# A change to a kernel

A Trainium2 kernel in raw Bass for eight cores. Each change is traced through the code before it is run; then its result is given, and at the end why.

## The inputs

From the reference program:

~~~python
kernel_name = 'mk_seq_preln_d1_jaxref_r4_5c32e5'
_drawn_inputs = setup_inputs
def setup_inputs(seed: int=0):
    np.random.seed(seed)
    _w = jnp.asarray
    def _L0_attn_setup():
        import jax, jax.numpy as jnp
        import numpy as np
        B, T, D, C = (4, 2048, 256, 64)
        key = jax.random.key(seed)
        k1, k2, k3 = jax.random.split(key, 3)
        out = jax.random.normal(k1, (B, T, D), jnp.float32)
        W_write = jax.random.normal(k2, (D, D), jnp.float32) / np.float32(np.sqrt(D))
        W_read = jax.random.normal(k3, (D, D), jnp.float32) / np.float32(np.sqrt(D))
        decay = jnp.float32(4.6)
        log_alpha = jnp.log(jnp.float32(0.03))
        return {'out': out, 'W_write': W_write, 'W_read': W_read, 'decay': decay, 'log_alpha': log_alpha}
    _L0_attn_in = _L0_attn_setup()
    def _L0_ffn_setup():
        import jax, jax.numpy as jnp
        import numpy as np
        HID = 256
        INTER = 1024
        RDIM = 128
        HEADS = 4
        NUM_EXPERTS = 4096
        NUM_KEYS = 128
        TOPK = 8
        B, T = (2, 512)
        key = jax.random.key(seed)
        ks = jax.random.split(key, 8)
        s = lambda fan_in: 1.0 / np.sqrt(fan_in)
        return {'hidden_states': jax.random.normal(ks[0], (B, T, HID), jnp.float32), 'Wq': jax.random.normal(ks[1], (HEADS * RDIM, HID), jnp.float32) * s(HID), 'keys': jax.random.normal(ks[2], (HEADS, NUM_KEYS, 2, RDIM // 2), jnp.float32) * s(RDIM // 2), 'down_embed': jax.random.normal(ks[3], (NUM_EXPERTS, HID), jnp.float32) * 0.02, 'up_embed': jax.random.normal(ks[4], (NUM_EXPERTS, HID), jnp.float32) * 0.02, 'Wg': jax.random.normal(ks[5], (INTER, HID), jnp.float32) * s(HID), 'Wu': jax.random.normal(ks[6], (INTER, HID), jnp.float32) * s(HID), 'Wd': jax.random.normal(ks[7], (HID, INTER), jnp.float32) * s(INTER)}
    _L0_ffn_in = _L0_ffn_setup()
    _d = {'L0_attn_out': _L0_attn_in['out'], 'L0_attn_W_write': _L0_attn_in['W_write'], 'L0_attn_W_read': _L0_attn_in['W_read'], 'L0_attn_decay': _L0_attn_in['decay'], 'L0_attn_log_alpha': _L0_attn_in['log_alpha'], 'L0_ffn_Wq': _L0_ffn_in['Wq'], 'L0_ffn_keys': _L0_ffn_in['keys'], 'L0_ffn_down_embed': _L0_ffn_in['down_embed'], 'L0_ffn_up_embed': _L0_ffn_in['up_embed'], 'L0_ffn_Wg': _L0_ffn_in['Wg'], 'L0_ffn_Wu': _L0_ffn_in['Wu'], 'L0_ffn_Wd': _L0_ffn_in['Wd']}
    _x0 = _d['L0_attn_out']
    _d['L0_attn_out'] = jax.random.normal(jax.random.fold_in(jax.random.key(seed), 1), (8, 512, 256), dtype=_x0.dtype)
    del _x0
    return _d
def setup_inputs(seed=0):
    import zlib
    import numpy as np
    out = dict(_drawn_inputs(seed))
    spreads = {}
    factors = {'L0_ffn_Wq': 8.0, 'L0_ffn_keys': 8.0, 'L0_ffn_down_embed': 8.0, 'L0_ffn_up_embed': 8.0}
    for name, (base, spread) in spreads.items():
        noise = np.random.default_rng([zlib.crc32(name.encode()), seed]).standard_normal(out[name].shape)
        drawn = base * np.exp(spread * noise) if base else spread * noise
        out[name] = jnp.asarray(drawn.astype(out[name].dtype))
    for name, factor in factors.items():
        out[name] = (out[name] * factor).astype(out[name].dtype)
    return out
~~~

## The kernel

This version passes the check below. Parts that the changes do not touch are left out, as marked.

~~~python
from contextlib import ExitStack
import concourse.bass as bass
from concourse import mybir
ALU = mybir.AluOpType
ACT = mybir.ActivationFunctionType
F32, F16, BF16, I32, U32 = mybir.dt.float32, mybir.dt.float16, mybir.dt.bfloat16, mybir.dt.int32, mybir.dt.uint32
AX_X = mybir.AxisListType.X
NCORES = 8
P = 128
T, D = 512, 256
NQ = T // P
KC = D // P
INTER = 1024
NIC = INTER // P
# ... lines 15 to 17 left out
NI = NE // P
# ... lines 19 to 26 left out
NDOWN = NPIECE // 2
BLOCKS = NI // NDOWN
NCHUNK = 4
CHUNK = P // NCHUNK
# ... lines 31 to 33 left out
def dense_kernel(nc, x, wwrite, wreadT, scalars, wq, keys, down, up, wg, wu, wd,
                 ident_d, diffs_d, causal_d, iota_d, rank_d, umask_d, out):
    ctx = ExitStack()
    with ctx:
        def sbuf(name, cols, dt=F32):
            return ctx.enter_context(nc.sbuf_tensor(name, [P, cols], dt))
        sems = {}
        def sem(name):
            if name not in sems:
                sems[name] = ctx.enter_context(nc.semaphore(name))
            return sems[name]
# ... lines 45 to 47 left out
            def take(self, n, dt=F32):
                words = n if dt in (F32, I32, U32) else n // 2
                v = self.whole[:, self.at:self.at + words]
                self.at += words
                assert self.at <= self.whole.shape[1], self.at
                return v if dt == F32 else v.bitcast(dt)
        embs = sbuf("embs", NPIECE * PIECE)
        raw_emb = embs[:, :]
        parts = embs[:, :].bitcast(F16).rearrange("p (m s c) -> p m s c", m=NPIECE, s=2)
        def down_w(s, k, i):
            at = k * BLOCKS * P + (i % BLOCKS) * P
            return parts[:, i // BLOCKS, s, at:at + P]
        def up_w(s, i):
            at = (i % BLOCKS) * D
            return parts[:, NDOWN + i // BLOCKS, s, at:at + D]
# ... lines 63 to 72 left out
        zone = sbuf("zone", NI * T)
        silu_z = zone[:, :].rearrange("p (i t) -> p i t", i=NI)
        s = Region(zone)
        raw_gu = s.take(2 * KC * INTER)
        raw_wd = s.take(NIC * D)
# ... lines 78 to 85 left out
        h_s = s.take(2 * NIC * T, F16).rearrange("p (s c t) -> p s c t", s=2, c=NIC)
        wd_s = s.take(2 * NIC * D, F16).rearrange("p (s c d) -> p s c d", s=2, c=NIC)
        gate = s.take(2 * T).rearrange("p (n t) -> p n t", n=2)
        h32 = s.take(3 * T).rearrange("p (n t) -> p n t", n=3)
        one_hot = sbuf("one_hot", 6144)
# ... lines 91 to 101 left out
            return a_sb[:, n, :, at:at + NI]
        late = sbuf("late", 5 * KC * INTER // 2)
        wgu_s = late[:, 0:4 * KC * INTER // 2].bitcast(F16).rearrange("p (s g k n) -> p s g k n", s=2, g=2, k=KC)
        s = Region(late)
        g32 = s.take(2 * QUARTER * P)
        xperm = s.take(NCHUNK * D).rearrange("p (c d) -> p c d", c=NCHUNK)
        P_LATE = s.at
        p_late = [s.take(NI // 2 * QUARTER * NQ).rearrange("p (i t) -> p i t", i=NI // 2) for _ in range(4)]
        NSCALED = 3
        VECTOR_SCALED = 8
        scaled_sb = sbuf("scaled", NSCALED * PIECE)
# ... lines 113 to 119 stand in the diff
        p_late += [x1[:, 2 * n:2 * n + 2].rearrange("p q d -> p (q d)").rearrange("p (i t) -> p i t", i=NI // 2) for n in range(2)]
        top = s.take(2 * NQ * HEADS * TOPK).rearrange("p (g q h k) -> p g q h k", g=2, q=NQ, h=HEADS)
        topi = s.take(2 * NQ * HEADS * TOPK, U32).rearrange("p (g q h k) -> p g q h k", g=2, q=NQ, h=HEADS)
        comb = s.take(HEADS * 64).rearrange("p (h a b) -> p h a b", h=HEADS, a=TOPK)
        best = s.take(NQ * PICKS).rearrange("p (q h k) -> p q h k", q=NQ, h=HEADS)
        besti = s.take(NQ * PICKS, U32)
        rank_of = [s.take(NQ * PICKS, U32) for _ in range(2)]
        pick = [v.bitcast(F32) for v in rank_of]
        topf = s.take(2 * NQ * HEADS * TOPK).rearrange("p (g c r) -> p g c r", g=2, r=8)
        past = s.take(NQ * PICKS)
        esub = s.take(NQ * PICKS)
        esum = s.take(NQ * HEADS)
        table = s.take(3 * NQ * PICKS).rearrange("p (n c) -> p n c", n=3)
        tab16 = s.take(4 * P, F16).rearrange("p (n t) -> p n t", n=4)
        hit_i = s.take(BUILD * NI, F16).rearrange("p (g i) -> p g i", g=BUILD)
        hit_p = s.take(2 * BUILD * NI, F16).rearrange("p (s g i) -> p s g i", s=2, g=BUILD)
        stats = s.take(NQ * 6).rearrange("p (q n) -> p q n", q=NQ)
        mv = s.take(NQ * 2).rearrange("p (q n) -> p q n", q=NQ)
        half_var, std, r0, r1, step, shift = (s.take(NQ) for _ in range(6))
        ident = s.take(P)
        iota = s.take(P, F16)
        rank = s.take(TOPK)
# ... lines 142 to 147 stand in the diff
        PAIR = (0, 4, 6, 2)
        SCORE_BANK = (4, 5, 0, 1)
        FOLD_BANK = (6, 7, 0, 1)
        WARM_UP = 11
        ACT_FROM, ACT_MASKS = 5, 2
# ... lines 153 to 158 stand in the diff
        mx, mxr, pw, rp, ws = (10 * n for n in range(5))
        SIM_OUT, GATE_IN, H_SCALE, MLP_OUT, Z_IN0, Z_IN, PROB, EXP_OUT = range(50, 58)
        DEC, LA, NEG, POS, NAB, EXPN, LNN, LOGG, ALPHA, EPSILON = range(60, 70)
        SQUARES = 72
        UNUSED = 80
        def weight_parts(m):
            return (kf_s[:, m].rearrange("p k n -> p (k n)"), wgu_s[:, m, 0].rearrange("p k n -> p (k n)"),
# ... lines 166 to 171 stand in the diff
        EXP_AFTER = 3
        DOWN_PIECE_AFTER = (0, 2, 3, 7, 9, 11, 13)
        UP_SQUARES_AFTER = (7, 7, 9)
        KEEP_AFTER = (17, 18, 21, 22, 26, 27)
        EARLY = 6
        ITEMS = [(n // 4, n % 4, range(0, NI // 2)) for n in range(EARLY)]
        ITEMS += [(0, n, range(NI // 2 + h * NI // 4, NI // 2 + (h + 1) * NI // 4)) for h in range(2) for n in range(4)]
        ITEMS += [(1, n, range(0, NI)) for n in (2, 3)] + [(1, n, range(NI // 2, NI)) for n in (0, 1)]
        THIRD, LAST_CUT, WHOLE, ALL_WHOLE = EARLY, EARLY + 4, EARLY + 8, len(ITEMS)
        ITEMS += [(c, e, range(0, NI)) for c in range(2, NCHUNK) for e in range(4)]
        BUILD_AFTER = (ALL_WHOLE - 1, ALL_WHOLE + 1, ALL_WHOLE + 3)
# ... lines 183 to 200 left out
        def g_ready(engine, c, first):
            k = {0: 3, NI // 2: THIRD + 3, 3 * NI // 4: LAST_CUT + 3}[first] if c == 0 else ALL_WHOLE + 4 * c - 5
# ... lines 203 to 208 left out
        def _(sp):
            sp.dma_start(xin[:, 0:2], x.rearrange("(q t) d -> t q d", t=P)[:, 0:2]).then_inc(sem("x_in0"), 16)
            sp.dma_start(col(DEC, 2), scalars).then_inc(sem("scal_in"), 16)
            for dst, src in ((ident, ident_d), (ww_sb, wwrite.rearrange("(k p) d -> p k d", p=P)),
                             (wr_sb, wreadT.rearrange("(k p) d -> p k d", p=P))):
                sp.dma_start(dst, src).then_inc(sem("mat_in"), 16)
# ... lines 215 to 223 left out
            for dst, src in ((iota, iota_d), (rank, rank_d), (umask, umask_d)):
                sp.dma_start(dst, src).then_inc(sem("const_in"), 16)
# ... lines 226 to 229 left out
            sp.wait_ge(sem("gu_full"), NIC)
# ... lines 231 to 238 left out
        def _(pe):
            def three(dst, stat, mov, ks=KC):
                n = 0
                for k in range(ks):
                    for s, m in HALVES:
                        last = pe.matmul(dst, stat(s, k), mov(m, k), start=(n == 0), stop=(n == 3 * ks - 1))
                        n += 1
                return last
            pe.wait_ge(sem("warm"), 1)
            for _ in range(WARM_UP):
                pe.matmul(bank(3), warm[:, 0:P], warm[:, P:], start=True, stop=True)
            def fold_attention(ec):
                pe.wait_ge(sem("mat_in"), 48)
                for k in range(KC):
                    last = pe.matmul(bank(2)[:, ec * D:(ec + 1) * D], ww_sb[:, k, ec * P:(ec + 1) * P], wr_sb[:, k, :],
                                     start=(k == 0), stop=(k == KC - 1))
                last.then_inc(sem("wc_full"), 1)
            def fold_keys(dc):
                for n in range(2):
                    for g in range(4):
                        last = pe.matmul(bank(FOLD_BANK[2 * dc + n])[:, g * NK:(g + 1) * NK],
                                         wq_sb[:, 4 * n + g, dc * P:(dc + 1) * P], keys_sb[:, 4 * n + g, :], start=True, stop=True)
                    last.then_inc(sem("kf_full"), 1)
            def transposed(dst, src, half, done):
                for q in (2 * half, 2 * half + 1):
                    for kc in range(KC):
                        at = (2 * kc + q % 2) * P
                        last = pe.transpose(dst[:, at:at + P], src[:, q, kc * P:(kc + 1) * P], ident)
                last.then_inc(sem(done), 1)
            fold_attention(0)
            pe.wait_ge(sem("xhat_first"), 1)
            transposed(bank(0), xhat, 0, "t1_full")
            pe.wait_ge(sem("xhat_second"), 1)
            transposed(bank(1), xhat, 1, "t1_full")
# ... lines 273 to 275 left out
            for s in range(NQ):
                for k in range(KC):
                    last = pe.matmul(bank(SCORE_BANK[s])[:, 0:T - P * s], xT[:, k, s * P:(s + 1) * P], xT[:, k, 1 + s * P:1 + T],
# ... lines 279 to 281 left out
            for n in range(2):
                for q in (2 * n, 2 * n + 1):
                    for k in range(KC):
                        last = pe.matmul(bank(2 + n)[:, (q % 2) * D:(q % 2 + 1) * D], xT[:, k, 1 + q * P:1 + (q + 1) * P],
                                         wc[:, k, :], start=(k == 0), stop=(k == KC - 1))
                last.then_inc(sem("v_full"), 1)
            def reads(n):
                pe.wait_ge(sem("v_out"), n + 1)
                for q in (2 * n, 2 * n + 1):
                    pe.wait_ge(sem("att"), q + 1)
                    for s in range(q + 1):
# ... lines 293 to 298 stand in the diff
                transposed(bank(2 + half), x2n, half, "t2_full")
            def similarities(q, n):
                pe.wait_ge(sem("x2_hi"), q // 2 + 1)
                for s, m in HALVES:
                    if (s, m) == (1, 0):
                        pe.wait_ge(sem("x2_lo"), KC * (q // 2 + 1))
                    for k in range(KC):
                        last = pe.matmul(bank(PAIR[q] + n), x2s[:, s, k].rearrange("p (t q) -> p q t", q=NQ)[:, q],
                                         kf_s[:, m, k, n * 512:(n + 1) * 512], start=((s, m, k) == (0, 0, 0)),
# ... lines 308 to 313 stand in the diff
            pe.wait_ge(sem("att"), NQ)
            fold_keys(1)
            reads(1)
            second_transpose(0)
            pe.wait_ge(sem("kf_lo"), 2 * KC)
            similarities(0, 0)
# ... lines 320 to 328 stand in the diff
                if c < 4:
                    pe.wait_ge(sem("sim_out"), 2 * c + 2)
                else:
                    pe.wait_ge(sem("mlp_free"), c - 3)
                for g in range(2):
                    if c == 0:
                        pe.wait_ge(sem(("gate_lo", "up_lo")[g]), 1)
                    if c == NIC // 2:
                        pe.wait_ge(sem("up_lo"), 2)
                    last = three(bank(PAIR[c % 4] + g), lambda s, k: wgu_s[:, s, g, k, c * P:(c + 1) * P],
# ... lines 339 to 350 stand in the diff
                for n in (2 * half, 2 * half + 1):
                    last = three(bank(DOWN_BANK + half)[:, (n % 2) * D:(n % 2 + 1) * D], lambda s, c: h_s[:, s, c, n * P:(n + 1) * P],
                                 lambda s, c: wd_s[:, s, c, :], ks=NIC)
                last.then_inc(sem("down_full"), 1)
            def tables():
                pe.wait_ge(sem("indices"), 1)
                pe.wait_ge(sem("probs"), 1)
                for m in range(3):
                    last = pe.transpose(bank(TABLE_BANK)[:, m * P:(m + 1) * P], table[:, m, :], ident)
                last.then_inc(sem("tab_full"), 1)
            def scatter(n):
# ... lines 362 to 373 left out
                for t in range(QUARTER):
                    g = (n % 2) * QUARTER + t
                    for part in range(2):
                        last = pe.matmul(bank(4 + 2 * (n % 2) + t // 4)[:, (t % 4) * P:(t % 4 + 1) * P],
# ... lines 378 to 380 left out
            def up_proj(c, blocks):
                if blocks[0] == 0 or (c == 0 and blocks[0] >= NI // 2):
                    g_ready(pe, c, blocks[0])
                if blocks[0] == 0 and c >= 2:
                    pe.wait_ge(sem("fin"), c - 1)
                for i in blocks:
                    if c == 0 and i % BLOCKS == 0:
                        pe.wait_ge(sem("emb_lo"), NDOWN + i // BLOCKS + 1)
                    for m, w in HALVES:
                        last = pe.matmul(bank(UP_BANK[c % 2])[:, 0:D], g_s[:, c % 2, m, i, :], up_w(w, i),
                                         start=(i == 0 and (m, w) == HALVES[0]), stop=(i == NI - 1 and (m, w) == HALVES[-1]))
                if blocks[-1] == NI - 1:
# ... lines 393 to 398 stand in the diff
                    mlp_down(DOWN_AFTER.index(i))
                for n, at in enumerate(SCATTER_AFTER):
                    if i == at:
                        scatter(n)
            pe.wait_ge(sem("z_out"), NI - 1)
            scattered = len(SCATTER_AFTER)
            for n in range(NQUARTER):
                c, e = n // 4, n % 4
                up_proj(c, range(e * NI // 4, (e + 1) * NI // 4))
                for _ in range(SCATTERS_AFTER_UP[n] if n < len(SCATTERS_AFTER_UP) else 1):
                    if scattered < NQUARTER:
# ... lines 410 to 412 left out
        def _(act):
            def copy(dst, src, scale=1.0):
                return act.activation(dst, src, ACT.Copy, scale=scale)
# ... lines 416 to 421 left out
            def normalised(norm, n, dst, src, tiles, done):
                act.wait_ge(sem(norm + "_scale"), n + 1)
                for q in tiles:
                    last = act.activation(dst[:, q], src[:, q], ACT.Identity, bias=shift[:, q:q + 1], scale=r1[:, q:q + 1])
                last.then_inc(sem(done), 1)
# ... lines 427 to 439 left out
            act.activation(decay_tab, diffs, ACT.Exp, scale=col(LOGG)).then_inc(sem("decay_exp"), 1)
            def squares(n, src, into):
                if n >= 2:
                    act.wait_ge(sem("squares"), n)
                act.activation(squared[n][0:src.shape[0]], src, ACT.Square, accum_out=into).then_inc(sem("squares"), 1)
            act.wait_ge(sem("wc_full"), 2)
            copy(wc.rearrange("p k d -> p (k d)"), bank(2), col(ALPHA)).then_inc(sem("wc"), 1)
            act.wait_ge(sem("max_zero"), 1)
            act.wait_ge(sem("wq_in"), 16)
            squares(0, wq_sb.rearrange("p g d -> p (g d)"), col(mx + WQ)[0:HALF])
# ... lines 450 to 452 left out
            for n in range(2):
                act.wait_ge(sem("v_full"), n + 1)
                copy(v_sb[:, 2 * n:2 * n + 2].rearrange("p q d -> p (q d)"), bank(2 + n)).then_inc(sem("v_out"), 1)
            def kf_hi(n):
                act.wait_ge(sem("kf_full"), n + 1)
                copy(kf_s[:, 0, n // 2, n % 2 * 512:(n % 2 + 1) * 512], bank(FOLD_BANK[n]), col(ws + KF)).then_inc(sem("kf_hi"), 1)
            def x2_hi(half):
                act.wait_ge(sem("t2_full"), half + 1)
                copy(x2s[:, 0].rearrange("p k (t q) -> p k q t", q=NQ)[:, :, 2 * half:2 * half + 2],
                     bank(2 + half).rearrange("p (k q t) -> p k q t", k=KC, q=2), X_SCALE).then_inc(sem("x2_hi"), 1)
            act.wait_ge(sem("wd_in"), 16)
            squares(1, raw_wd, col(mx + WD_))
            def table_squares(n):
                act.wait_ge(sem(f"dn_in{n}" if n < 4 else f"upw_in{n - 4}"), 16)
                squares(2 + n, raw_emb[:, n * LOOK:(n + 1) * LOOK], col(SQUARES + n) if n else col(mx + DN0))
# ... lines 468 to 477 left out
            load_table(ACT.Silu, 3)
            normalised("ln2", 1, x2n, x1, (3,), "x2n_second")
            x2_hi(1)
            act.wait_ge(sem("w_scales"), 1)
            copy(gate_hi, raw_gu[:, 0:KC * INTER], col(ws + WG)).then_inc(sem("gate_hi"), 1)
            act.wait_ge(sem("up_scaled"), 1)
            copy(up_hi, raw_up).then_inc(sem("up_hi"), 1)
            def sim_out(q):
                for n in range(2):
                    act.wait_ge(sem("sim_full"), 2 * q + n + 1)
                    copy(sim[:, q, 4 * n:4 * n + 4].rearrange("p g k -> p (g k)"), bank(PAIR[q] + n),
                         col(SIM_OUT)).then_inc(sem("sim_out"), 1)
            def silu_gate(c):
                act.wait_ge(sem("gu_full"), c + 1)
                if c >= 2:
                    act.wait_ge(sem("mlp_free"), c - 1)
                act.activation(gate[:, c % 2], bank(PAIR[c % 4]), ACT.Silu, scale=col(GATE_IN)).then_inc(sem("gate"), 1)
            def h_hi(c):
                act.wait_ge(sem("mlp_free"), c + 1)
                copy(h_s[:, 0, c], h32[:, c % 3]).then_inc(sem("h_hi"), 1)
            def emb_hi(m):
                if m < VECTOR_SCALED:
                    act.wait_ge(sem("dn_scales"), 1 if m < 2 else 2)
                    if m >= NSCALED:
                        act.wait_ge(sem("emb_lo"), m - NSCALED + 1)
                    copy(scaled[:, m % NSCALED], raw_emb[:, m * PIECE:(m + 1) * PIECE], col(ws + (DN0 if m < 2 else DN))).then_inc(sem("dn_scaled"), 1)
                    act.wait_ge(sem("dn_scaled"), m + 1)
                else:
                    act.wait_ge(sem("scaled"), m - VECTOR_SCALED + 1)
# ... lines 507 to 513 stand in the diff
                    act.wait_ge(sem("perm_in"), 16 * NCHUNK * NQ)
                copy(p_late[n], bank(4 + 2 * (n % 2), 2).rearrange("p (t i) -> p i t", i=NI)[:, NI // 2:]).then_inc(sem("p_late"), 1)
            def g_hi(k):
                act.wait_ge(sem("g32"), k + 1)
                if k == 0:
                    act.wait_ge(sem("z_full"), NI // 2)
                if k == 4:
                    act.wait_ge(sem("z_full"), 3 * NI // 4)
                if k == WHOLE:
                    act.wait_ge(sem("z_full"), NI)
                if ITEMS[k][0] >= 2:
# ... lines 525 to 533 left out
            for c in range(1, NIC):
# ... lines 535 to 540 left out
            h_hi(NIC - 1)
# ... lines 542 to 544 left out
            for i in range(NI):
# ... lines 546 to 548 left out
                if i == TABLES_AFTER:
                    act.wait_ge(sem("tab_full"), 1)
                    copy(tab16[:, 0:2], bank(TABLE_BANK)[:, 0:2 * P].rearrange("p (n t) -> p n t", n=2)).then_inc(sem("tab_ij"), 1)
                    copy(tab16[:, 2], bank(TABLE_BANK)[:, 2 * P:3 * P], P_SCALE).then_inc(sem("tab_hi"), 1)
                if i in DOWN_PIECE_AFTER:
                    emb_hi(1 + DOWN_PIECE_AFTER.index(i))
                if i == EXP_AFTER:
                    act.wait_ge(sem("esub"), 1)
                    act.activation(esub, esub, ACT.Exp).then_inc(sem("exped"), 1)
                    load_table(ACT.Silu, 4)
# ... lines 559 to 578 left out
        def _(dve):
            def chained(name, between=()):
                count = [0]
                between = list(between)
                def link(ins):
                    count[0] += 1
                    ins.then_inc(sem(name), 1)
                    if between:
                        between.pop(0)()
                    dve.wait_ge(sem(name), count[0])
                return link
            def split(dst, src, scale, hi):
                return dve.scalar_tensor_tensor(dst, src, scale, hi, ALU.mult, ALU.subtract)
            def step_past():
                dve.sem_inc(sem("dve_steps"), 1)
            def moments(src, tiles):
                for q in tiles:
                    last = dve.bn_stats(stats[:, q], src[:, q])
                return last
            def norm_scale(norm, n, tiles, link, left):
# ... lines 599 to 603 left out
                dve.wait_ge(sem(norm + "_var"), n + 1)
                link(dve.tensor_scalar(half_var[:, part], mv[:, part, 1], EPS, -0.5, ALU.add, ALU.mult))
                dve.wait_ge(sem(norm + "_std"), n + 1)
                link(dve.reciprocal(r0[:, part], std[:, part]))
                link(dve.tensor_tensor(step[:, part], r0[:, part], r0[:, part], ALU.mult))
                link(dve.tensor_tensor(step[:, part], step[:, part], half_var[:, part], ALU.mult))
                link(dve.scalar_tensor_tensor(r1[:, part], step[:, part], 1.5, r0[:, part], ALU.add, ALU.mult))
                dve.scalar_tensor_tensor(shift[:, part], mv[:, part, 0], -1.0, r1[:, part], ALU.mult, ALU.mult).then_inc(sem(norm + "_scale"), 1)
            def normalise(dst, src, tiles, done):
                for q in tiles:
                    last = dve.tensor_scalar(dst[:, q], src[:, q], mv[:, q, 0:1], r1[:, q:q + 1], ALU.subtract, ALU.mult)
# ... lines 615 to 636 stand in the diff
                dve.scalar_tensor_tensor(col(LOGG), col(POS), -1.0, col(LNN), ALU.mult, ALU.subtract).then_inc(sem("log_gamma"), 1)
            dve.memset(warm, 0.0).then_inc(sem("warm"), 1)
# ... lines 639 to 644 stand in the diff
                if q % 2 == 0:
                    dve.wait_ge(sem(f"x_in{q // 2}"), 16)
                moments(xin, (q,)).then_inc(sem("ln1_stats"), 1)
            for q in range(NQ - 1):
                dve.wait_ge(sem("ln1_stats"), q + 1)
                aggregate(q)
            dve.wait_ge(sem("ln1_stats"), NQ)
            norm_scale("ln1", 0, range(NQ), chained("ln1_chain"), (3,))
            normalise(xhat, xin, (0, 1), "xhat_first")
            dve.wait_ge(sem("scal_in"), 16)
            dve.tensor_scalar(col(NEG), col(DEC), -1.0, None, ALU.mult).then_inc(sem("scal_chain"), 1)
# ... lines 656 to 658 left out
            for n in range(2):
                dve.wait_ge(sem("t1_full"), n + 1)
                dve.tensor_copy(xT[:, :, 1 + n * T // 2:1 + (n + 1) * T // 2],
                                bank(n).rearrange("p (k t) -> p k t", k=KC)).then_inc(sem("xT"), 1)
            def masked(s):
                dve.wait_ge(sem("s_full"), s + 1)
                dve.tensor_tensor(att[s], bank(SCORE_BANK[s])[:, 0:T - P * s], decay_tab[:, 0:T - P * s], ALU.mult).then_inc(sem("att"), 1)
            log_gamma()
            dve.wait_ge(sem("key_in"), 16)
            dve.wait_ge(sem("max_zero"), 1)
            dve.tensor_reduce(col(mx + KEY)[0:HALF], keys_sb.rearrange("p g k -> p (g k)"), AX_X, ALU.max, apply_absolute_value=True).then_inc(sem("key_max"), 1)
            dve.wait_ge(sem("gate_in"), 16)
            largest(mx + WG, raw_gu[:, 0:KC * INTER], "w_max")
# ... lines 672 to 678 stand in the diff
            dve.wait_ge(sem("kf_chain"), 1)
            dve.tensor_scalar(col(pw + WQ), col(mxr + WQ), 2.0 ** 64, 2.0 ** -48, ALU.mult, ALU.max).then_inc(sem("kf_chain"), 1)
            dve.wait_ge(sem("kf_chain"), 2)
            dve.tensor_scalar(col(pw + KEY), col(mxr + KEY), 2.0 ** -48, 2.0 * HALF, ALU.max, ALU.mult).then_inc(sem("kf_chain"), 1)
            dve.wait_ge(sem("kf_chain"), 4)
            dve.tensor_tensor(col(pw + KF), col(pw + WQ), col(pw + KEY), ALU.mult).then_inc(sem("kf_chain"), 1)
            dve.wait_ge(sem("kf_chain"), 5)
            dve.reciprocal(col(rp + KF), col(pw + KF)).then_inc(sem("kf_chain"), 1)
            dve.tensor_scalar(col(SIM_OUT), col(pw + KF), 1.0 / (X_SCALE * W_SCALE), None, ALU.mult).then_inc(sem("sim_scale"), 1)
            dve.wait_ge(sem("kf_chain"), 6)
            dve.tensor_scalar(col(ws + KF), col(rp + KF), W_SCALE, None, ALU.mult).then_inc(sem("kf_scales"), 1)
            dve.wait_ge(sem("up_in"), 16)
            largest(mx + WU, raw_gu[:, KC * INTER:], "w_max")
# ... lines 692 to 695 left out
            def kf_low(n):
                at = slice(n % 2 * 512, (n % 2 + 1) * 512)
                dve.wait_ge(sem("kf_hi"), n + 1)
                split(kf_s[:, 1, n // 2, at], bank(FOLD_BANK[n]), col(ws + KF), kf_s[:, 0, n // 2, at]).then_inc(sem("kf_lo"), 1)
            def x2_low(half):
                dve.wait_ge(sem("x2_hi"), half + 1)
                for k in range(KC):
                    hi, lo = (x2s[:, m, k].rearrange("p (t q) -> p q t", q=NQ)[:, 2 * half:2 * half + 2] for m in range(2))
                    split(lo, bank(2 + half)[:, 2 * k * P:2 * (k + 1) * P].rearrange("p (q t) -> p q t", q=2), X_SCALE,
                          hi).then_inc(sem("x2_lo"), 1)
            def down_step(n):
                def run():
                    if n:
# ... lines 709 to 715 stand in the diff
                dve.tensor_tensor(x1[:, 2 * n:2 * n + 2].rearrange("p q d -> p (q d)"), bank(4 + n),
                                  xin[:, 2 * n:2 * n + 2].rearrange("p q d -> p (q d)"), ALU.add).then_inc(sem("x1"), 1)
                dve.wait_ge(sem("x1"), n + 1)
            def second_norm(n):
                link = chained(f"ln2_chain{n}")
                link(moments(x1, (2 * n, 2 * n + 1)))
                norm_scale("ln2", n, (2 * n, 2 * n + 1), link, (2 * n, 2 * n + 1))
                normalise(x2n, x1, (2 * n,), "x2n_first")
            after_attention(0)
            second_norm(0)
            for m in (0, 2, 1, 3):
                kf_low(m)
            after_attention(1)
# ... lines 729 to 736 stand in the diff
            link(dve.tensor_scalar(col(Z_IN0), col(pw + DN0), 1.0 / (X_SCALE * W_SCALE), None, ALU.mult))
            dve.sem_inc(sem("w_scales"), 1)
            dve.sem_inc(sem("dn_scales"), 1)
            x2_low(1)
            raw_up = raw_gu[:, KC * INTER:]
            dve.tensor_scalar(raw_up, raw_up, col(ws + WU), None, ALU.mult).then_inc(sem("up_scaled"), 1)
            dve.tensor_scalar(raw_wd, raw_wd, col(ws + WD_), None, ALU.mult).then_inc(sem("down_scaled"), 1)
            def top8_halves(q):
                dve.wait_ge(sem("sim_out"), 2 * q + 2)
                if q:
                    dve.wait_ge(sem("topped"), q)
# ... lines 748 to 771 left out
            def hidden(c):
# ... lines 773 to 775 left out
                dve.scalar_tensor_tensor(h32[:, c % 3], bank(PAIR[c % 4] + 1), col(H_SCALE), gate[:, c % 2],
                                         ALU.mult, ALU.mult).then_inc(sem("mlp_free"), 1)
# ... lines 778 to 804 left out
            def softmax():
                link = chained("softmax_chain")
                dve.wait_ge(sem("exped"), 1)
                e3 = esub.rearrange("p (g k) -> p g k", k=8)
                link(dve.tensor_reduce(esum, e3, AX_X, ALU.add))
                link(dve.reciprocal(esum, esum))
                dve.tensor_tensor(table[:, 2, :].rearrange("p (g k) -> p g k", k=8), e3,
                                  esum.unsqueeze(2).to_broadcast([P, NQ * HEADS, 8]), ALU.mult).then_inc(sem("probs"), 1)
            def add_mlp(half):
                dve.wait_ge(sem("down_full"), half + 1)
                dve.wait_ge(sem("perm_in"), 16 * NCHUNK * NQ)
                for n in (2 * half, 2 * half + 1):
                    last = dve.scalar_tensor_tensor(xperm[:, n], bank(DOWN_BANK + half)[:, (n % 2) * D:(n % 2 + 1) * D], col(MLP_OUT),
# ... lines 818 to 841 left out
            def product(k):
# ... lines 843 to 850 left out
                if k == 0:
                    dve.wait_ge(sem("z_out"), NI // 2)
                if k == THIRD:
                    dve.wait_ge(sem("z_out"), 3 * NI // 4)
                if k == LAST_CUT:
                    dve.wait_ge(sem("z_out"), NI)
# ... lines 857 to 862 left out
                probs = (bank(4 + 2 * (n % 2), 2).rearrange("p (t i) -> p i t", i=NI)[:, here] if from_psum else
                         p_late[n][:, blocks[0] - NI // 2:blocks[-1] + 1 - NI // 2])
                dve.scalar_tensor_tensor(g_full(k), probs, col(PROB), silu_z[:, here, t0:t0 + QUARTER * NQ],
# ... lines 866 to 873 left out
            def emb_scaled(m):
                dve.wait_ge(sem("emb_lo"), m - NSCALED + 1)
                dve.tensor_scalar(scaled[:, m % NSCALED], raw_emb[:, m * PIECE:(m + 1) * PIECE], col(ws + UP), None,
                                  ALU.mult).then_inc(sem("scaled"), 1)
            def finish(c):
# ... lines 879 to 881 left out
                dve.scalar_tensor_tensor(xperm[:, c], bank(UP_BANK[c % 2])[:, 0:D], col(EXP_OUT), xperm[:, c],
                                         ALU.mult, ALU.add).then_inc(sem("fin"), 1)
            dve.wait_ge(sem("gate_hi"), 1)
            split(gate_lo, raw_gu[:, 0:KC * INTER], col(ws + WG), gate_hi).then_inc(sem("gate_lo"), 1)
# ... lines 886 to 892 left out
            hidden(2)
            top8_pairs(2)
            hidden(3)
            hidden(4)
            top8_halves(3)
            hidden(5)
            hidden(6)
            dve.wait_ge(sem("squares"), 6)
            dve.tensor_copy(col(SQUARES), col(mx + DN0)).then_inc(sem("first_quarter"), 1)
            dve.wait_ge(sem("first_quarter"), 1)
            dve.tensor_reduce(col(mx + DN), col(SQUARES, 4), AX_X, ALU.add).then_inc(sem("squared"), 1)
# ... lines 904 to 911 stand in the diff
            ranks()
            select()
            link = chained("w2_chain")
            link(dve.tensor_tensor(col(MLP_OUT), col(pw + WG), col(pw + WU), ALU.mult))
            link(dve.scalar_tensor_tensor(col(MLP_OUT), col(MLP_OUT), 8 / W_SCALE, col(pw + WD_), ALU.mult, ALU.mult))
            softmax()
            indices()
            dve.wait_ge(sem("upw_in3"), 16)
            largest(SQUARES + 7, raw_emb[:, (NDOWN * PIECE + 3 * LOOK):], "up_largest")
            dve.wait_ge(sem("tab_hi"), 1)
            split(tab16[:, 3], bank(TABLE_BANK)[:, 2 * P:3 * P], P_SCALE, tab16[:, 2]).then_inc(sem("tab_lo"), 1)
            build(0)
            add_mlp(0)
            add_mlp(1)
            build(1)
            dve.wait_ge(sem("up_largest"), 1)
            dve.tensor_tensor(col(SQUARES + 7), col(SQUARES + 7), col(SQUARES + 7), ALU.mult).then_inc(sem("up_largest"), 1)
            dve.wait_ge(sem("up_largest"), 2)
            dve.wait_ge(sem("squares"), 9)
# ... lines 931 to 938 stand in the diff
            product(0)
            emb_scaled(NDOWN + 1)
            product(1)
            emb_scaled(NDOWN + 2)
            g_lo(0)
            product(2)
            emb_scaled(NDOWN + 3)
            product(3)
            g_lo(1)
            emb_scaled(NDOWN + 4)
            build(3)
# ... lines 950 to 968 left out
                product(k)
                if k not in (LAST_CUT, ALL_WHOLE):
                    g_lo(k - 1)
                if k == ALL_WHOLE - 1:
                    g_lo(k)
                if k in BUILD_AFTER:
                    build(ACT_FROM + BUILD_AFTER.index(k))
                if k in (ALL_WHOLE + 1, ALL_WHOLE + 5):
                    finish(ITEMS[k][0] - 2)
            g_lo(len(ITEMS) - 1)
            finish(NCHUNK - 2)
# ... lines 980 to 998 stand in the diff
            for n in range(2):
                lo, raw, hi = (v.rearrange("p (k n) -> p k n", k=KC)[:, :, n * INTER // 2:(n + 1) * INTER // 2]
                               for v in (up_lo, raw_gu[:, KC * INTER:], up_hi))
                pool.tensor_tensor(lo, raw, hi, ALU.subtract).then_inc(sem("up_lo"), 1)
            pool.wait_ge(sem("down_hi"), 1)
            pool.tensor_tensor(down_lo, raw_wd, down_hi, ALU.subtract).then_inc(sem("down_lo"), 1)
            def emb_lo(m):
                pool.wait_ge(sem("emb_hi"), m + 1)
                pool.tensor_tensor(parts[:, m, 1], scaled[:, m % NSCALED], parts[:, m, 0], ALU.subtract).then_inc(sem("emb_lo"), 1)
            def h_lo(c):
                pool.wait_ge(sem("h_hi"), c + 1)
                pool.tensor_tensor(h_s[:, 1, c], h32[:, c % 3], h_s[:, 0, c], ALU.subtract).then_inc(sem("h_lo"), 1)
            def select():
                pool.wait_ge(sem("hit"), 3)
                pool.tensor_tensor(hit_key[1], hit[1], topf[:, 1].unsqueeze(2).to_broadcast([P, NQ * HEADS, 8, 8]), ALU.mult).then_inc(sem("second_keys"), 1)
            def differ(n):
                if n == 0:
                    pool.wait_ge(sem("tab_ij"), 1)
                if n >= 2:
                    pool.wait_ge(sem("p_full"), 2 * (n - 2) + 2)
                pool.tensor_tensor(b_sb[:, n % 2], iota.unsqueeze(1).to_broadcast([P, BUILD, P]),
                                   tab16[:, 1, BUILD * n:BUILD * (n + 1)].unsqueeze(2).to_broadcast([P, BUILD, P]),
                                   ALU.subtract).then_inc(sem("b_differ"), 1)
            for c in range(NIC):
# ... lines 1023 to 1031 stand in the diff
            emb_lo(3)
# ... lines 1033 to 1040 stand in the diff
                emb_lo(m)
            differ(3)
            emb_lo(NDOWN + 2)
            emb_lo(NDOWN + 3)
            differ(4)
            for m in range(4, NDOWN):
                emb_lo(NDOWN + m)
            differ(ACT_FROM)
            for k in range(EARLY, len(ITEMS)):
                if k in POOL_LOW:
                    pool.wait_ge(sem("g_hi"), k + 1)
# ... lines 1052 to 1054 left out
def kernel(L0_attn_out, L0_attn_W_write, L0_attn_W_read, L0_attn_decay, L0_attn_log_alpha, L0_ffn_Wq,
# ... lines 1056 to 1065 left out
    down = np.asarray(L0_ffn_down_embed).reshape(NDOWN, BLOCKS * P, KC, P).transpose(3, 0, 2, 1).reshape(P, -1)
# ... lines 1067 to 1095 left out
    done = np.stack([r.results[b]["out_0"] for b in range(NCORES)]).reshape(NCORES, NCHUNK, CHUNK, NQ, D)
    return np.ascontiguousarray(done.transpose(0, 3, 1, 2, 4)).reshape(NCORES, T, D)
~~~

## The check

Each version is built for the chip and then run in the instruction-level simulator with its race detector on. The run must end, and the outputs must be finite and agree with the reference within bounds. A version can fail by a data race, a semaphore race, a deadlock, NaN or inf, wrong values, a read of memory that it has not written, or a refusal by the build. The simulator fills memory that was never written with NaN and refuses most reads of bytes that still belong to an earlier tile.

## Change 1, to the kernel above

~~~diff
--- before.py
+++ after.py
@@ -113,7 +113,7 @@
         scaled = scaled_sb[:, :].rearrange("p (n c) -> p n c", c=PIECE)
         squared = [scaled[:, n].bitcast(BF16) for n in (0, 1, 0, 2, 2, 2)]
         squared += [late[:, P_LATE + n * PIECE:P_LATE + (n + 1) * PIECE].bitcast(BF16) for n in (0, 1, 0)]
-        small = sbuf("small", 6000)
+        small = sbuf("small", 6104)
         s = Region(small)
         x2s = s.take(2 * KC * T, F16).rearrange("p (s k t) -> p s k t", s=2, k=KC)
         x1 = s.take(NQ * D).rearrange("p (q d) -> p q d", q=NQ)
@@ -142,6 +142,7 @@
         umask = s.take(NQ)
         scal = s.take(96)
         warm = s.take(P + 512, F16)
+        ones = s.take(P)
         psum = ctx.enter_context(nc.psum_tensor("psum", [P, 8 * 512], F32))
         def bank(n, count=1):
             return psum[:, 512 * n:512 * (n + count)]
@@ -153,6 +154,8 @@
         UP_BANK = (2, 3)
         DOWN_BANK = 6
         TABLE_BANK = 4
+        KEY_SUM_BANK, W_SUM_BANK, TABLE_SUM_BANK = 3, 2, 3
+        Z_BANKS = 3
         def col(n, k=1):
             return scal[:, n:n + k]
         KF, WG, WU, WD_, DN0, DN, UP, WQ, KEY = range(9)
@@ -166,6 +169,7 @@
                     wgu_s[:, m, 1].rearrange("p k n -> p (k n)"), wd_s[:, m].rearrange("p c d -> p (c d)"))
         LOOK = NDOWN * PIECE // 4
         DOWN_AFTER, TABLES_AFTER = (3, 7), 7
+        DOWN_SUM_AFTER, UP_SUM_AFTER = 1, 22
         UP_PIECE_AFTER = (17, 18, 20, 22, 23, 25, 27, 29)
         SCATTER_AFTER = (9, 11, 19, 20, 23, 24, 28, 30)
         SCATTERS_AFTER_UP = (0, 0, 0, 2)
@@ -293,6 +297,8 @@
                         last = pe.matmul(bank(4 + n)[:, (q % 2) * D:(q % 2 + 1) * D], att[s][:, (q - s) * P:(q - s + 1) * P],
                                          v_sb[:, s, :], start=(s == 0), stop=(s == q))
                 last.then_inc(sem("r_full"), 1)
+            def summed(dst, src, done):
+                pe.matmul(dst, ones, src, start=True, stop=True).then_inc(sem(done), 1)
             def second_transpose(half):
                 pe.wait_ge(sem("x2n_first"), half + 1)
                 pe.wait_ge(sem("x2n_second"), half + 1)
@@ -308,6 +314,11 @@
                                          stop=((s, m, k) == (1, 0, KC - 1)))
                 last.then_inc(sem("sim_full"), 1)
             reads(0)
+            pe.wait_ge(sem("squares"), 1)
+            pe.wait_ge(sem("key_max"), 1)
+            pe.wait_ge(sem("ones"), 1)
+            pe.wait_ge(sem("v_out"), 2)
+            summed(bank(KEY_SUM_BANK)[:, 0:2], col(mx + WQ, 2), "key_summed")
             pe.wait_ge(sem("wq_in"), 16)
             pe.wait_ge(sem("key_in"), 16)
             fold_keys(0)
@@ -320,9 +331,15 @@
             pe.wait_ge(sem("x1"), 2)
             similarities(0, 1)
             similarities(1, 0)
+            pe.wait_ge(sem("key_sums"), 1)
             second_transpose(1)
             similarities(1, 1)
+            pe.wait_ge(sem("w_max"), 2)
+            pe.wait_ge(sem("squares"), 3)
+            summed(bank(W_SUM_BANK)[:, 0:4], col(mx + WG, 4), "w_summed")
             for q in range(2, NQ):
+                if q == 3:
+                    pe.wait_ge(sem("w_scales"), 1)
                 for n in range(2):
                     similarities(q, n)
             for c in range(NIC):
@@ -339,12 +356,12 @@
                                  lambda s, k: x2s[:, s, k])
                 last.then_inc(sem("gu_full"), 1)
             def z(i):
-                if i < 4:
+                if i < Z_BANKS:
                     pe.wait_ge(sem("mlp_free"), (5, 8)[i // 2])
                 else:
-                    pe.wait_ge(sem("z_out"), i - 3)
+                    pe.wait_ge(sem("z_out"), i - Z_BANKS + 1)
                 pe.wait_ge(sem("emb_lo"), i // BLOCKS + 1)
-                three(bank(i % 4), lambda s, k: down_w(s, k, i), lambda s, k: x2s[:, s, k]).then_inc(sem("z_full"), 1)
+                three(bank(i % Z_BANKS), lambda s, k: down_w(s, k, i), lambda s, k: x2s[:, s, k]).then_inc(sem("z_full"), 1)
             def mlp_down(half):
                 pe.wait_ge(sem("h_lo"), NIC)
                 pe.wait_ge(sem("down_lo"), 1)
@@ -393,6 +410,14 @@
                     last.then_inc(sem("up"), 1)
             for i in range(NI):
                 z(i)
+                if i == DOWN_SUM_AFTER:
+                    pe.wait_ge(sem("squared"), 1)
+                    pe.wait_ge(sem("mlp_free"), NIC)
+                    summed(bank(TABLE_SUM_BANK)[:, 0:1], col(mx + DN), "e_summed")
+                if i == UP_SUM_AFTER:
+                    pe.wait_ge(sem("upw_squared"), 1)
+                    pe.wait_ge(sem("dn_scales"), 2)
+                    summed(bank(TABLE_SUM_BANK)[:, 1:2], col(mx + UP), "e_summed")
                 if i == TABLES_AFTER:
                     tables()
                 if i in DOWN_AFTER:
@@ -507,7 +532,7 @@
                 copy(parts[:, m, 0], scaled[:, m % NSCALED]).then_inc(sem("emb_hi"), 1)
             def silu_of(i):
                 act.wait_ge(sem("z_full"), i + 1)
-                act.activation(silu_z[:, i], bank(i % 4), ACT.Silu, scale=col(Z_IN0 if i < 2 * BLOCKS else Z_IN)).then_inc(sem("z_out"), 1)
+                act.activation(silu_z[:, i], bank(i % Z_BANKS), ACT.Silu, scale=col(Z_IN0 if i < 2 * BLOCKS else Z_IN)).then_inc(sem("z_out"), 1)
             def keep_late(n):
                 act.wait_ge(sem("p_used"), n + 1)
                 if n == 4:
@@ -615,22 +640,22 @@
                 last.then_inc(sem(done), 1)
             def largest(n, v, done):
                 dve.tensor_reduce(col(n), v, AX_X, ALU.max, apply_absolute_value=True).then_inc(sem(done), 1)
-            def scales(first, n, link):
-                link(dve.tensor_scalar(col(mxr + first, n), col(mxr + first, n), 1e-30, None, ALU.max))
+            def scales(first, n, link, total):
+                link(dve.tensor_scalar(col(mxr + first, n), total, 1e-30, None, ALU.max))
                 link(dve.tensor_scalar(col(pw + first, n).bitcast(I32), col(mxr + first, n).bitcast(I32), EXPONENT, None, ALU.bitwise_and))
                 link(dve.reciprocal(col(rp + first, n), col(pw + first, n)))
                 link(dve.tensor_scalar(col(ws + first, n), col(rp + first, n), W_SCALE, None, ALU.mult))
-            def root_scale_steps(first, n):
+            def root_scale_steps(first, n, total):
                 return (
-                    lambda: dve.tensor_scalar(col(mxr + first, n), col(mxr + first, n), 1e-36, None, ALU.max),
+                    lambda: dve.tensor_scalar(col(mxr + first, n), total, 1e-36, None, ALU.max),
                     lambda: dve.tensor_scalar(col(pw + first, n).bitcast(I32), col(mxr + first, n).bitcast(I32), 1, EXPONENT,
                                               ALU.arith_shift_right, ALU.bitwise_and),
                     lambda: dve.tensor_scalar(col(pw + first, n), col(pw + first, n), 2.0 ** 64, None, ALU.mult),
                     lambda: dve.reciprocal(col(rp + first, n), col(pw + first, n)),
                     lambda: dve.tensor_scalar(col(ws + first, n), col(rp + first, n), W_SCALE, None, ALU.mult),
                 )
-            def root_scales(first, n, link):
-                for run in root_scale_steps(first, n):
+            def root_scales(first, n, link, total):
+                for run in root_scale_steps(first, n, total):
                     link(run())
             def log_gamma():
                 dve.wait_ge(sem("ln_scal"), 1)
@@ -639,6 +664,7 @@
             dve.memset(xT[:, :, 0:1], 0.0).then_inc(sem("zero_col"), 1)
             dve.memset(col(EPSILON), EPS).then_inc(sem("epsilon"), 1)
             dve.memset(col(mx + WQ, 2), 0.0).then_inc(sem("max_zero"), 1)
+            dve.memset(ones, 1.0).then_inc(sem("ones"), 1)
             def aggregate(q):
                 return dve.bn_aggr(mv[:, q], stats[:, q])
             for q in range(NQ):
@@ -672,7 +698,9 @@
             dve.wait_ge(sem("decay_tab"), 1)
             for s in range(2):
                 masked(s)
-            dve.wait_ge(sem("key_maxed"), 1)
+            dve.wait_ge(sem("key_summed"), 1)
+            dve.tensor_copy(col(mxr + WQ, 2), bank(KEY_SUM_BANK)[:, 0:2]).then_inc(sem("key_sums"), 1)
+            dve.wait_ge(sem("key_sums"), 1)
             dve.tensor_scalar(col(mxr + WQ).bitcast(I32), col(mxr + WQ).bitcast(I32), 1, EXPONENT,
                               ALU.arith_shift_right, ALU.bitwise_and).then_inc(sem("kf_chain"), 1)
             dve.tensor_scalar(col(mxr + KEY).bitcast(I32), col(mxr + KEY).bitcast(I32), EXPONENT, None, ALU.bitwise_and).then_inc(sem("kf_chain"), 1)
@@ -709,7 +737,7 @@
                         dve.wait_ge(sem("wd_chain"), n)
                     down_steps[n]().then_inc(sem("wd_chain"), 1)
                 return run
-            down_steps = root_scale_steps(WD_, 2)
+            down_steps = root_scale_steps(WD_, 2, bank(W_SUM_BANK)[:, 2:4])
             dve.wait_ge(sem("xsum"), 1)
             def after_attention(n):
                 dve.wait_ge(sem("r_full"), n + 1)
@@ -729,8 +757,8 @@
             x2_low(0)
             second_norm(1)
             link = chained("w_chain", [down_step(m) for m in range(len(down_steps))])
-            dve.wait_ge(sem("w_maxed"), 1)
-            scales(WG, 2, link)
+            dve.wait_ge(sem("w_summed"), 1)
+            scales(WG, 2, link, bank(W_SUM_BANK)[:, 0:2])
             link(dve.tensor_scalar(col(GATE_IN), col(pw + WG), 1.0 / (X_SCALE * W_SCALE), None, ALU.mult))
             link(dve.tensor_scalar(col(H_SCALE), col(rp + WG), 1.0 / (8 * X_SCALE * W_SCALE), None, ALU.mult))
             dve.wait_ge(sem("wd_chain"), len(down_steps))
@@ -904,8 +932,8 @@
             hidden(7)
             top8_pairs(3)
             link = chained("dn_chain")
-            dve.wait_ge(sem("e_maxed"), 1)
-            root_scales(DN, 1, link)
+            dve.wait_ge(sem("e_summed"), 1)
+            root_scales(DN, 1, link, bank(TABLE_SUM_BANK)[:, 0:1])
             link(dve.tensor_scalar(col(Z_IN), col(pw + DN), 1.0 / (X_SCALE * W_SCALE), None, ALU.mult))
             link(dve.tensor_scalar(col(PROB), col(rp + DN), 16 / P_SCALE, None, ALU.mult))
             dve.sem_inc(sem("dn_scales"), 1)
@@ -931,8 +959,8 @@
             dve.tensor_reduce(col(mx + UP), col(SQUARES + 4, 4), AX_X, ALU.add).then_inc(sem("upw_squared"), 1)
             build(2)
             link = chained("upw_chain")
-            dve.wait_ge(sem("e_maxed"), 2)
-            root_scales(UP, 1, link)
+            dve.wait_ge(sem("e_summed"), 2)
+            root_scales(UP, 1, link, bank(TABLE_SUM_BANK)[:, 1:2])
             link(dve.tensor_scalar(col(EXP_OUT), col(pw + DN), 1.0 / 16, None, ALU.mult))
             link(dve.scalar_tensor_tensor(col(EXP_OUT), col(EXP_OUT), 1.0 / W_SCALE, col(pw + UP), ALU.mult, ALU.mult))
             emb_scaled(NDOWN)
@@ -980,19 +1008,12 @@
             finish(NCHUNK - 1)
         @block.gpsimd
         def _(pool):
-            MAX = bass.bass_isa.ReduceOp.max
             pool.wait_ge(sem("xhat_first"), 1)
             pool.wait_ge(sem("xhat_second"), 1)
             pool.tensor_tensor(xin, xin, xhat, ALU.add).then_inc(sem("xsum"), 1)
             pool.wait_ge(sem("causal_in"), 16)
             pool.wait_ge(sem("decay_exp"), 1)
             pool.tensor_tensor(decay_tab, decay_tab, causal, ALU.mult).then_inc(sem("decay_tab"), 1)
-            pool.wait_ge(sem("squares"), 1)
-            pool.wait_ge(sem("key_max"), 1)
-            pool.partition_all_reduce(col(mxr + WQ, 2), col(mx + WQ, 2), P, MAX).then_inc(sem("key_maxed"), 1)
-            pool.wait_ge(sem("w_max"), 2)
-            pool.wait_ge(sem("squares"), 3)
-            pool.partition_all_reduce(col(mxr + WG, 4), col(mx + WG, 4), P, MAX).then_inc(sem("w_maxed"), 1)
             kf_hi, gate_hi, up_hi, down_hi = weight_parts(0)
             kf_lo, gate_lo, up_lo, down_lo = weight_parts(1)
             pool.wait_ge(sem("up_hi"), 1)
@@ -1023,9 +1044,6 @@
                 h_lo(c)
                 if c == 2:
                     emb_lo(0)
-                if c == 6:
-                    pool.wait_ge(sem("squared"), 1)
-                    pool.partition_all_reduce(col(mxr + DN), col(mx + DN), P, MAX).then_inc(sem("e_maxed"), 1)
             emb_lo(1)
             select()
             emb_lo(2)
@@ -1033,8 +1051,6 @@
             differ(0)
             differ(1)
             emb_lo(4)
-            pool.wait_ge(sem("upw_squared"), 1)
-            pool.partition_all_reduce(col(mxr + UP), col(mx + UP), P, MAX).then_inc(sem("e_maxed"), 1)
             differ(2)
             emb_lo(5)
             for m in range(6, NDOWN + 2):
~~~

### Trace

**Step 1, the hunks in order.**
- `small` grows from 6000 to 6104 columns, and `ones = s.take(P)` is added.
- Constants: sum banks 3, 2, 3; `Z_BANKS = 3`; `DOWN_SUM_AFTER, UP_SUM_AFTER = 1, 22`.
- PE gains `summed`, called for key sums (bank 3), weight sums (bank 2) and table sums (bank 3, columns 0 and 1), with waits on `key_sums` and `w_scales`.
- `z` and `silu_of` rotate over three banks instead of four.
- DVE `scales` and `root_scales` take a `total` from PSUM; there is a memset of `ones` and a copy to `mxr`; waits move from `*_maxed` to `*_summed`.
- Pool loses four `partition_all_reduce` calls and their waits.

**Step 2, operands and space.** `ones` is 128 fp32 words and the buffer grows by 104, so 24 spare words would have to exist already. `take` asserts the bound, and the full sum includes left-out lines, so it cannot be formed here. `ones` is memset to 1.0 and PE waits `sem("ones")` first. The sum operands: `col(mx + WQ, 2)` is zeroed, then partly filled under `squares` 1 and `key_max`; `col(mx + WG, 4)` is WG, WU, WD_, DN0, covered by `w_max` 2 and `squares` 3. A matmul from SBUF into PSUM, with DVE reading one PSUM input, is legal by the Trainium skill's PSUM page.

**Step 3, key sum in bank 3.** Could the matmul meet ACT still reading bank 3? `pe.wait_ge(sem("v_out"), 2)` puts both v copies before it. Could PE write bank 3 again while DVE reads it? The next printed write is `second_transpose(1)` into `bank(3)`, behind `pe.wait_ge(sem("key_sums"), 1)`, which the DVE copy increments on completion. `reads(0)` needs `att` 2; DVE does `masked(0)` and `masked(1)` before waiting on `key_summed`. No cycle there.

**Step 4, weight sum in bank 2.** Bank 2 held `second_transpose(0)`. `similarities(0, 0)` waits `x2_lo` at KC, and x2_low in turn waited on `x2_hi`, so both readers are finished. The next write is `similarities(3, 0)`, as PAIR[3] = 2, behind `w_scales` 1. DVE issues that `sem_inc` after linked steps and after `wd_chain` reaches 5, so the reads of columns 0:2 and 2:4 are complete. The chain has at least six links to run the five down steps between. `x2_low(1)` comes after `w_summed`, but PE needs it only at q = 2, later than the sum. The placement of `squares(2)` on ACT is in left-out lines; the printed code shows no cycle.

**Step 5, z on three banks.** z(0) and z(1) wait `mlp_free` 5, covering c = 4 in banks 0 and 1. z(2) waits (5, 8)[1] = 8, covering c = 7 in bank 2. z(3) reuses bank 0 and waits `z_out` 1; z(16) reuses bank 1 from z(13) and waits 14; z(31) uses bank 1 and waits 29. `silu_of` uses the same modulus. After the loop `z_out` 31 covers z(29), the last tenant of bank 2, before `up_proj(0)` enters it. That rotation is consistent.

**Step 6, first table sum.** After z(1), PE waits `squared` 1 and `mlp_free` 8. Bank 3's last reader is `hidden(7)`, which is covered. DVE does `squared` after `hidden(6)`, then `hidden(7)`, then `e_summed` 1. PE has issued all eight MLP chunks before the z loop, so this closes. Column 1 is written later, behind `dn_scales` 2, after DVE's read of column 0.

**Step 7, second table sum: can PE reach i = 22?** DVE's order is: reduce with `upw_squared`, `build(2)`, `dve.wait_ge(sem("e_summed"), 2)`, `root_scales(UP, ...)`, `emb_scaled(NDOWN)`, then `product(0)`. So no up piece is scaled and no product runs until PE has passed z(22).

What does z(22) need? `pe.wait_ge(sem("z_out"), i - Z_BANKS + 1)` gives 20, so `silu_of(19)` must have run; z(21) needs 19, so `silu_of(18)`.

What does ACT do around i = 17? `DOWN_PIECE_AFTER` has seven entries and calls `emb_hi(1 + ...)`, giving pieces 1 to 7. `UP_PIECE_AFTER = (17, 18, 20, 22, 23, 25, 27, 29)` has eight entries for pieces 8 to 15, with `VECTOR_SCALED = 8`. `emb_hi(8)` takes the else branch: `act.wait_ge(sem("scaled"), m - VECTOR_SCALED + 1)`, a wait for 1. That semaphore's printed increment is in `emb_scaled`, first called with NDOWN = 8, after `e_summed` 2.

The call of `emb_hi` under `UP_PIECE_AFTER` and the `silu_of(i)` call are in left-out lines; their names and piece counts fix the schedule closely.

**Step 8, following the waits by hand.** ACT performs `silu_of(17)` and stops at `emb_hi(8)`, with `z_out` at 18. PE runs z(20), needing 18, and stops at z(21), needing 19. The sum under `if i == UP_SUM_AFTER` is after z(22), so `e_summed` stays at 1. DVE waits for 2, so `scaled` stays at 0, which holds ACT. Three engines form a ring: PE on ACT, ACT on DVE, DVE on PE. Engine queues run in program order, so none can pass its wait.

Could ACT be running ahead of the z loop? `silu_of(i)` waits `z_full` i + 1, which z supplies in order, so it cannot.

A second strand agrees: `KEEP_AFTER` begins at 17, and `keep_late(0)` waits `p_used` 1. Its increment is left out, but `product` is the printed DVE consumer of those PSUM probabilities, and `product(0)` is also past the stalled wait.

Before the change, Pool supplied `e_maxed` 2 as soon as `upw_squared` arrived, independent of PE's z position. Its removal ties that value to PE's program order. The earlier supply is feasible in data: `upw_squared` needs `squares` 9 from ACT near i = 9 and add_mlp after z(7), so the position 22 alone makes the ring.

**Step 9, remaining places.** `up_proj` with c = 1 writes bank 3, but it waits through `g_ready` on items whose products follow the UP chain on DVE, so the column 1 read is finished. Sums in place of maxima enlarge the powers of two. The output factors use the same `pw` columns, so the change costs only fp16 headroom; W_SCALE is left out, and the loss cannot be sized exactly. That is a doubt behind the stall.

**Step 10, weighing.** The bank reuse and operand checks close. The ring of step 8 does not depend on timing: PE cannot reach its second table sum until ACT passes i = 17, and ACT cannot pass it until DVE has that sum. No output is finished before then. A stalled run is expected, with the precision question of step 9 a distant second.

Verdict before the run: it deadlocks (chance of passing: 6 in 100).

### Result

The version deadlocked.

~~~text
DeadlockException: Deadlock detected!
simulate(): machine quiescent with 26 timeline(s) still parked — deadlock:
  core 0 I-1693: parked on SemWait { wait: SyncWait { sync_type: semaphore, id: 212, ant_name: Some("scaled"), wait_mode: sem_ge_imm, wait_value: Some(1), wait_reg: None }, receive_overhead_ns: 8 }
  core 0 I-2260: parked on SemWait { wait: SyncWait { sync_type: semaphore, id: 160, ant_name: Some("e_summed"), wait_mode: sem_ge_imm, wait_value: Some(2), wait_reg: None }, receive_overhead_ns: 7 }
  core 0 I-2586: parked on SemWait { wait: SyncWait { sync_type: semaphore, id: 207, ant_name: Some("emb_hi"), wait_mode: sem_ge_imm, wait_value: Some(9), wait_reg: None }, receive_overhead_ns: 35 }
[cut]
~~~

## Trying a fix

Steps 7 and 8 found this ring. Of the printed waits, I-1693 wants `scaled` 1, I-2260 wants `e_summed` 2 and I-2586 wants `emb_hi` 9; the rest is cut. `UP_SUM_AFTER = 22` is at fault. The sum must precede ACT's stop after i = 17, and likely `scatter(2)` after z(19); 16 does.

~~~diff
--- before.py
+++ after.py
@@ -170,5 +170,5 @@
         LOOK = NDOWN * PIECE // 4
         DOWN_AFTER, TABLES_AFTER = (3, 7), 7
-        DOWN_SUM_AFTER, UP_SUM_AFTER = 1, 22
+        DOWN_SUM_AFTER, UP_SUM_AFTER = 1, 16
         UP_PIECE_AFTER = (17, 18, 20, 22, 23, 25, 27, 29)
         SCATTER_AFTER = (9, 11, 19, 20, 23, 24, 28, 30)
~~~

z(16) needs `z_out` 14, and `upw_squared` needs `squares` 9 from ACT near i = 9 and `add_mlp` after z(7), so neither depends on ACT passing 17. `dn_scales` 2 still guards column 0, and z leaves bank 3 alone. The new sum adds no space and no count. Left are waits in left-out lines and the fp16 headroom lost by sums replacing maxima, which the stall hid; both look modest. Chance of passing: 85 in 100.

The patched version passed the check.

The run confirms that a sum after z(16) breaks the ring and that values stay within bounds; no chip ran the patched version. It cures the fault and keeps the whole change, but PE waits for `upw_squared` six z blocks earlier. "The sum must precede ACT's stop after i = 17" is too strict: z(19) needs only `z_out` 17, which `silu_of(17)` exceeds. The scatter(2) limit is a guess at left-out lines.

## Why change 1 failed

The rule comes from the code: a value that another engine waits for must not sit behind work that needs that engine's later progress. Before the change, Pool supplied the total at its own place in its stream, with no need for z(22). These are semaphore waits on in-order streams, so a chip would likely hang too; not run there.

The trace in hindsight. Steps 7 and 8 decided it, finding the ring PE, ACT, DVE. One detail of step 8 likely does not hold: that PE runs z(20) and stops at z(21).

Step 8 overlooked `SCATTER_AFTER`, which puts scatter(2) right after z(19). It writes the banks that scatter(0) filled and that `product(0)` reads, and `product(0)` comes after the wait for `e_summed` 2. So PE has to be held at scatter(2), before z(20), if the banks are not to be overwritten early; the wait itself is in left-out lines. If that wait is on `product(0)`, PE and DVE already hold each other, without the leg through ACT. The sum after z(22) is out of reach either way. In the patched version it comes after z(16), before both limits.

Steps 7 and 8 also guessed at left-out lines: the `emb_hi` call under `UP_PIECE_AFTER`, NDOWN = 8, and `silu_of(17)` coming before `emb_hi(8)`. The message supports the first through its waits on `scaled` 1 and `emb_hi` 9, but does not show that order.

Step 9 and the try name the wrong cost when they speak of lost fp16 headroom. A larger `pw` makes `ws` smaller, so the scaled weights shrink: headroom grows, and what may be lost is precision in the small parts. That doubt applies equally to the patched version, which keeps the sums and stays within the check's bounds. The run of change 1 already closes step 2's space doubt, since the assertion in `take` is met before a simulation can start.

To carry over. When work moves from one engine's stream into another's, take every wait that the new stream must pass before it, those of helpers called between loop iterations included, and check that no producer of those values itself waits, before it produces them, directly or through a third engine, for the moved work's result.
